# A change to a kernel

A Trainium2 kernel in raw Bass. Each change is traced through the code before it is run; then its result is given, and at the end why.

## The inputs

From the reference program:

~~~python
kernel_name = 'mk_prb_d1_jaxref_r8_01c802'
~~~

The reference program's inputs, by name, type and shape:

~~~text
L0_attn_x: float32 [32, 256, 128]
L0_attn_wq: float32 [128, 1024]
L0_attn_wk: float32 [128, 256]
L0_attn_wv: float32 [128, 256]
L0_attn_wr: float32 [128, 64]
L0_attn_wo: float32 [1024, 128]
L0_ffn_Win: float32 [128, 64]
L0_ffn_bin_: float32 [64]
L0_ffn_W1: float32 [64, 16]
L0_ffn_b1: float32 [64, 16]
L0_ffn_W2: float32 [64, 16]
L0_ffn_b2: float32 [64]
L0_ffn_Wout: float32 [64, 128]
L0_ffn_bout: float32 [128]
~~~

## The kernel

This version passes the check below. Parts that the changes do not touch are left out, as marked.

~~~python
import concourse.bass as bass
from concourse import mybir
from contextlib import ExitStack
import numpy as np
B, N, E = 32, 256, 128
NH, NKV, D, ND = 16, 4, 64, 4
HP = NH // 2
NB = N // 128
F = D // 2
GH = 128 // F
NG = NH // GH
M, INNER = 64, 16
SCALE = float(D) ** -0.5
BIG = 1.0e9
EPS = 1.0e-5
ROUND = 12582912.0
TURN = 6.283185
C_ID, C_TRI, C_BEFORE, C_FREQ, C_COLS = 0, 128, 256, 384, 385
def shape_constants():
    c = np.zeros((128, C_COLS), np.float32)
    row, col = np.arange(128)[:, None], np.arange(128)[None, :]
    c[:, C_ID:C_ID + 128] = row == col
    c[:, C_TRI:C_TRI + 128] = np.where(col > row, -BIG, 0.0)
    c[:, C_BEFORE:C_BEFORE + 128] = row < col
    freq = 1.0 / 10000.0 ** (np.arange(0, D, 2, dtype=np.float64) / D)
    c[:, C_FREQ] = (freq / (2 * np.pi)).astype(np.float32)[np.arange(128) % F]
    return c
def routed_attention_block(nc, x, wq, wk, wv, wr, wo, Win, bin_, W1, b1, W2, b2, Wout, bout, consts, out):
    fp32, bf16 = mybir.dt.float32, mybir.dt.bfloat16
    ALU, ACT, AX = mybir.AluOpType, mybir.ActivationFunctionType, mybir.AxisListType
    ctx = ExitStack()
    with ctx:
        def sb(name, shape, dt=fp32):
            return ctx.enter_context(nc.sbuf_tensor(name, shape, dt))
        def sem(name):
            return ctx.enter_context(nc.semaphore(name))
# ... lines 37 to 79 left out
        smax = sb("smax", [128, NB * NH, 1])
        ssum = sb("ssum", [128, NB * NH, 1])
        wslot = sb("wslot", [128, 2, NB, NH, 2])
        pos_bf = sb("pos_bf", [128, NB * NH, 2], bf16)
        code = sb("code", [64, 2, 2, 2 * N])
        turns = sb("turns", [128, 2, 2 * N])
        whole = sb("whole", [128, 2, 2 * N])
        cs = sb("cs", [128, 2, NG, 2, 2 * N])
        pair_cs = sb("pair_cs", [128, 2, 2, 2 * N])
        prod = sb("prod", [128, 2, 2, 2 * N])
        rot = sb("rot", [128, 2, 2, 2 * N])
        qk = sb("qk", [128, 2, 2, 2, 2 * N])
        neg_s = sb("neg_s", [128, 2, 3, 512])
        neg_max = sb("neg_max", [128, 2, 4])
        expd = sb("expd", [128, 2, 3, 512])
        total = sb("total", [128, 2, 4])
        recip = sb("recip", [128, 2, 4])
        coef = sb("coef", [128, 2, 4])
        sums = sb("sums", [128, 2, 768])
        probs = sb("probs", [128, 2, 384])
        probsT = sb("probsT", [128, 2, 384])
        v_sb = sb("v_sb", [128, 2, NB, NKV * D])
        yT = sb("yT", [128, 2, HP, N])
        sT = sb("sT", [128, 2, 128])
        hT = sb("hT", [128, 4, 128])
        gT = sb("gT", [128, 2, 128])
        part = sb("part", [128, NB, E])
        res = sb("res", [128, 2, NB, E])
        wk_in = prod[:, 0, 0, 0:NKV * D]
        st = expd[:, 0, 0, 0:B * NB * 6].rearrange("p (t c) -> p t c", c=6)
        def pb(name):
            return ctx.enter_context(nc.psum_tensor(name, [128, 512], fp32))
        p_score = [pb(f"p_score{u}") for u in range(3)]
        p_q, p_k, p_misc, p_pt, p_y = (pb(n) for n in ("p_q", "p_k", "p_misc", "p_pt", "p_y"))
        consts_in, weights_in = sem("consts_in"), sem("weights_in")
        x_all_in, norm_step, std_ready = sem("x_all_in"), sem("norm_step"), sem("std_ready")
        norm_sync, weights_made, consts_made = sem("norm_sync"), sem("weights_made"), sem("consts_made")
        zeroed, stats_read = sem("zeroed"), sem("stats_read")
        x_ln_in = [sem("x_ln_in0"), sem("x_ln_in1")]
        x_res_in = [sem("x_res_in0"), sem("x_res_in1")]
        stored = [sem("stored0"), sem("stored1")]
        xn_made, xnT_mm, xnT_made = sem("xn_made"), sem("xnT_mm"), sem("xnT_made")
        logits_mm, logits_made, sT_made = sem("logits_mm"), sem("logits_made"), sem("sT_made")
        route_step, mem_made, slot_made, slot_exp = sem("route_step"), sem("mem_made"), sem("slot_made"), sem("slot_exp")
        diff_made, wslot_made = sem("diff_made"), sem("wslot_made")
        pos_mm, pos_sel, pos_made = sem("pos_mm"), sem("pos_sel"), sem("pos_made")
        code_mm, code_made = sem("code_mm"), sem("code_made")
        v_mm, v_made = sem("v_mm"), sem("v_made")
        turn_mm, turn_made, whole_made = sem("turn_mm"), sem("turn_made"), sem("whole_made")
        frac_made, abs_made, table_made = sem("frac_made"), sem("abs_made"), sem("table_made")
        q_mm, k_mm, q_prod, k_prod = sem("q_mm"), sem("k_mm"), sem("q_prod"), sem("k_prod")
        rot_made = sem("rot_made")
        qk_in = [sem("qk_in0"), sem("qk_in1")]
        first_table_made = sem("first_table_made")
        pair_cs_in = [sem("pair_cs_in0"), sem("pair_cs_in1")]
        score_mm, score_neg, exp_made, slots_added = sem("score_mm"), sem("score_neg"), sem("exp_made"), sem("slots_added")
        coef_step, probs_made, pt_mm, pt_made = sem("coef_step"), sem("probs_made"), sem("pt_mm"), sem("pt_made")
        y_mm, yT_made = sem("y_mm"), sem("yT_made")
        relu_made, g_step = sem("relu_made"), sem("g_step")
        pe_waited, dve_waited = sem("pe_waited"), sem("dve_waited")
        out_mm, out_read, out_made = sem("out_mm"), sem("out_read"), sem("out_made")
        WEIGHT_LOADS = 7 + 6 * NB
        x_tok = x.rearrange("b (n p) e -> p b n e", p=128)
        out_tok = out.rearrange("b (n p) e -> p b n e", p=128)
        def wait(eng, s, value):
            if not (isinstance(value, int) and value <= 0):
                eng.wait_ge(s, value)
        def first(b):
            return isinstance(b, int) and b == 0
        def loads_of(b, par):
            return b * 8 + (16 - 8 * par)
        def body(eng, steps, prologue):
            prologue()
            steps(0, 0, True)
            with eng.Fori(0, (B - 2) // 2) as i:
                steps(i * 2 + 1, 1, True)
                steps(i * 2 + 2, 0, True)
            steps(B - 1, 1, False)
        def lagged(b, k, lag):
            g = k - lag
            if g < 0:
                return b - 1, g + NH, not first(b)
            return b, g, g < NH
        def rotated(b, k, more):
            parts = {NH - 4: [], NH - 3: [(HP, 0), (HP, 1)]}.get(k, [(k // 2 + 2, k % 2)])
            here = [(b, hp, what) for hp, what in parts if hp < HP]
            return here + [(b + 1, hp - HP, what) for hp, what in parts if hp >= HP and more]
        block = ctx.enter_context(nc.Block())
        @block.sync
        def _(sp):
            def load_ln(nb, par):
                wait(sp, xn_made, nb - 1)
                sp.dma_start(x_ln[:, par], x_tok[:, bass.ds(nb, 1)]).then_inc(x_ln_in[par], 16)
            def place(b, hp, par):
                H, r = b * HP + hp, hp % 2
                wait(sp, score_mm, 6 * H - 6)
                if hp == 0:
                    sp.wait_ge(code_made, 2 * b + 2)
                for h in range(2):
                    head = 2 * hp + h
                    c0 = 64 - 64 * h
                    sp.dma_start(qk[c0:c0 + ND, r, :, h, :], code[ND * head:ND * head + ND, par]).then_inc(qk_in[r], 16)
                wait(sp, rot_made, 2 * H + 2)
                for h in range(2):
                    sp.dma_start(qk[64 * h:64 * h + 64, r, :, h, :], rot[64 * h:64 * h + 64, r]).then_inc(qk_in[r], 16)
            def replicate(b, hp, par):
                H, r = b * HP + hp, hp % 2
                wait(sp, k_prod, H - 1)
                if hp == 0:
                    sp.wait_ge(first_table_made, 2 * b + 2)
                if hp == GH // 2:
                    sp.wait_ge(table_made, 2 * b + 2)
                for h in range(2):
                    rows = cs[64 * (hp % 2) + F * h:64 * (hp % 2) + F * h + F, par, hp // 2]
                    for half in range(2):
                        to = 64 * h + F * half
                        sp.dma_start(pair_cs[to:to + F, r], rows).then_inc(pair_cs_in[r], 16)
            def prologue():
                sp.dma_start(cst[:, :], consts).then_inc(consts_in, 16)
                stage = cs[:, :, :, :, :].rearrange("p q a b c -> p (q a b c)").rearrange("p (t n e) -> p t n e", t=B, n=NB)
# ... lines 200 to 206 left out
                sp.dma_start(win_sb[:, :], Win).then_inc(weights_in, 16)
                sp.dma_start(bout_sb[:, :], bout.rearrange("(o e) -> o e", o=1).broadcast_to([128, E])).then_inc(weights_in, 16)
                col = lambda v: v.rearrange("(m o) -> m o", o=1)
                for blk in range(NB):
# ... lines 211 to 225 left out
            def steps(b, par, more):
                for k in range(NH):
                    if k == 0 and more:
                        load_ln(b + 1, 1 - par)
                    if k == NH - 1:
                        if not first(b):
                            sp.wait_ge(out_made, b)
                            sp.dma_start(out_tok[:, bass.ds(b - 1, 1)], res[:, 1 - par]).then_inc(stored[1 - par], 16)
                        if more:
                            if not first(b):
                                sp.wait_ge(stored[1 - par], loads_of(b - 1, 1 - par))
                            sp.dma_start(x_res[:, 1 - par], x_tok[:, bass.ds(b + 1, 1)]).then_inc(x_res_in[1 - par], 16)
                    if k % 2 == 1:
                        ahead = (k + 5) // 2
                        if ahead < HP:
                            replicate(b, ahead, par)
                        elif more and ahead > HP:
                            replicate(b + 1, ahead - HP, 1 - par)
                        now = (k + 3) // 2
                        if now < HP:
                            place(b, now, par)
                        elif more:
                            place(b + 1, now - HP, 1 - par)
                    if k == NH - 4 and more:
                        replicate(b + 1, 0, 1 - par)
# ... lines 251 to 256 left out
        def _(pe):
            mm = nc.tensor.matmul
            def transpose_x(nb, par):
                pe.wait_ge(xn_made, nb + 1)
                wait(pe, out_read, nb - 2)
                for blk in range(NB):
                    last = nc.tensor.transpose(p_misc[:, 128 * blk:128 * blk + 128], xn[:, blk, :], ident)
                last.then_inc(xnT_mm, 1)
            def logits(nb, par):
                pe.wait_ge(xnT_made, nb + 1)
                for blk in range(NB):
                    mm(p_misc[:, 64 * blk:64 * blk + 64], xnT[:, par, 128 * blk:128 * blk + 128], wr_sb[:, :],
                       start=True, stop=True)
                for blk in range(NB):
                    last = mm(p_misc[64 * blk:64 * blk + 64, 128:256], win_sb[:, :],
                              xnT[:, par, 128 * blk:128 * blk + 128], start=True, stop=True)
                last.then_inc(logits_mm, 1)
            def values(nb, par):
                pe.wait_ge(logits_made, nb + 1)
                pe.wait_ge(sT_made, nb + 1)
                for blk in range(NB):
                    last = mm(p_misc[:, 256 * blk:256 * blk + 256], xnT[:, par, 128 * blk:128 * blk + 128],
                              wv_sb[:, :], start=True, stop=True)
                last.then_inc(v_mm, 1)
            def positions(nb, par):
                pe.wait_ge(mem_made, nb + 1)
                pe.wait_ge(v_made, nb + 1)
                m = mem_bf[:, :, :].rearrange("p (n h) d -> p n (h d)", n=NB)
                mm(p_misc[:, 0:64], before_bf[:, :], m[:, 0], start=True, stop=True)
                mm(p_misc[:, 64:128], ones_bf[:, :], m[:, 0], start=True, stop=False)
                mm(p_misc[:, 64:128], before_bf[:, :], m[:, 1], start=False, stop=True).then_inc(pos_mm, 1)
            def codes(nb, par):
                pe.wait_ge(slot_made, nb + 1)
                pe.wait_ge(pos_sel, nb + 1)
                pe.sem_inc(pe_waited, 1)
                for s in range(2):
                    for blk in range(NB):
                        at = 256 * s + 128 * blk
                        last = nc.tensor.transpose(p_misc[0:64, at:at + 128], slot[:, s, NH * blk:NH * blk + NH, :].rearrange("p h d -> p (h d)"), ident)
                last.then_inc(code_mm, 1)
            def turn(nb, t):
                if t == 0:
                    pe.wait_ge(pos_made, nb + 1)
                    pe.wait_ge(code_made, 2 * nb + 2)
                wait(pe, turn_made, NG * nb + t)
                for s in range(2):
                    for blk in range(NB):
                        at = 256 * s + 128 * blk
                        for h in range(GH):
                            one = pos_bf[:, NH * blk + GH * t + h, s:s + 1].broadcast_to([128, F])
                            last = mm(p_misc[F * h:F * h + F, at:at + 128], one, ident_bf[:, :], start=True, stop=True)
                last.then_inc(turn_mm, 1)
            def project_q(b, hp, par):
                pe.wait_ge(xnT_made, b + 1)
                wait(pe, q_prod, b * HP + hp)
                mm(p_q[:, 0:256], wq_sb[:, 128 * hp:128 * hp + 128], xnT[:, par], start=True, stop=True)
                mm(p_q[:, 256:512], wq_rot[:, 128 * hp:128 * hp + 128], xnT[:, par], start=True, stop=True).then_inc(q_mm, 1)
            def project_k(b, hp, par):
                wait(pe, k_prod, b * HP + hp)
                kv = hp // 2
                mm(p_k[:, 0:256], wk_two[:, kv].rearrange("p a d -> p (a d)"), xnT[:, par], start=True, stop=True)
                mm(p_k[:, 256:512], wk_rot[:, kv].rearrange("p a d -> p (a d)"), xnT[:, par],
                   start=True, stop=True).then_inc(k_mm, 1)
            def scores(b, g):
                G, h, r = b * NH + g, g % 2, (g // 2) % 2
                H_in_ring = b * (HP // 2) + g // 4
                if h == 0:
                    pe.wait_ge(qk_in[r], 64 * H_in_ring + 64)
                q, key = qk[:, r, 0, h, :], qk[:, r, 1, h, :].rearrange("p (t j) -> p t j", t=2)
                wait(pe, score_neg, 3 * G - 2)
                for s in range(2):
                    last = mm(p_score[0][:, 256 * s:256 * s + 256], q[:, 256 * s:256 * s + 128], key[:, :, 0:128],
# ... lines 329 to 333 left out
            def transpose_probs(b, g):
                G = b * NH + g
                pe.wait_ge(probs_made, G + 1)
                wait(pe, pt_made, G)
                for j in range(3):
                    last = nc.tensor.transpose(p_pt[:, 128 * j:128 * j + 128], probs[:, g % 2, 128 * j:128 * j + 128], ident)
                last.then_inc(pt_mm, 1)
            def mix_values(b, g, par):
                G, h, kv = b * NH + g, g % 2, g // (NH // NKV)
                pe.wait_ge(pt_made, G + 1)
                pe.wait_ge(v_made, b + 1)
                if h == 0:
                    wait(pe, yT_made, b * HP + g // 2)
                rows, vs = slice(64 * h, 64 * h + 64), slice(D * kv, D * kv + D)
                mm(p_y[rows, 0:256], v_sb[:, par, 0, vs], probsT[:, g % 2, 0:256], start=True, stop=False)
                mm(p_y[rows, 128:256], v_sb[:, par, 1, vs], probsT[:, g % 2, 256:384], start=False, stop=True).then_inc(y_mm, 1)
            def project_out(b, par, blk):
                pe.wait_ge(yT_made, HP * b + HP)
                pe.wait_ge(g_step, INNER * (b + 1))
                o = p_misc[:, 128 * blk:128 * blk + 128]
                for hp in range(HP):
                    mm(o, yT[:, par, hp, 128 * blk:128 * blk + 128], wo_sb[:, hp, :], start=(hp == 0), stop=False)
                mm(o, gT[:, par, :], wout_sb[:, blk, :], start=False, stop=True).then_inc(out_mm, 1)
# ... lines 357 to 372 left out
            def steps(b, par, more):
                for k in range(NH + (0 if more else 4)):
                    if k < NH:
                        scores(b, k)
                    lb, g, there = lagged(b, k, 3)
                    if there:
                        transpose_probs(lb, g)
                    lb, g, there = lagged(b, k, 4)
                    if there:
                        mix_values(lb, g, par if k >= 4 else 1 - par)
                    if k < NH and k % 2 == 1:
                        hp = (k + 5) // 2
                        if hp < HP:
                            project_q(b, hp, par)
                        elif more and hp != HP + 1:
                            project_q(b + 1, hp - HP, 1 - par)
                    if more and k == NH - 2:
                        project_q(b + 1, 1, 1 - par)
                    if k < NH and k % 4 == 0:
                        hp = k // 2 + 2
                        if hp < HP:
                            project_k(b, hp, par)
                        elif more:
                            project_k(b + 1, 0, 1 - par)
                    if more and k == 0:
                        transpose_x(b + 1, 1 - par)
                    if more and k == 1:
                        logits(b + 1, 1 - par)
                    if more and k == 2:
                        values(b + 1, 1 - par)
                    if more and k == 3:
                        positions(b + 1, 1 - par)
                    if more and k == 5:
                        codes(b + 1, 1 - par)
                    if more and 6 <= k < 6 + NG:
                        turn(b + 1, k - 6)
                    if k == 11 and not first(b):
                        if more:
                            pe.wait_ge(turn_made, NG * (b + 2))
                        else:
                            pe.wait_ge(out_read, b - 1)
                        project_out(b - 1, 1 - par, 0)
                    if k == 12 and not first(b):
                        project_out(b - 1, 1 - par, 1)
# ... lines 417 to 421 left out
        def _(act):
            fn = nc.scalar.activation
            def keep_xT(nb, par):
                act.wait_ge(xnT_mm, nb + 1)
                wait(act, q_mm, HP * (nb - 1))
                fn(xnT[:, par], p_misc[:, 0:256], ACT.Copy).then_inc(xnT_made, 1)
            def keep_logits(nb, par):
                act.wait_ge(logits_mm, nb + 1)
                wait(act, wslot_made, nb)
                wait(act, relu_made, INNER * (nb - 1))
                fn(lg[:, :, :].rearrange("p a d -> p (a d)"), p_misc[:, 0:128], ACT.Copy).then_inc(logits_made, 1)
                fn(sT[:, par], p_misc[:, 128:256], ACT.Identity, bias=bin_sb[:, 0:1]).then_inc(sT_made, 1)
            def keep_values(nb, par):
                act.wait_ge(v_mm, nb + 1)
                wait(act, y_mm, NH * (nb - 1))
                fn(v_sb[:, par].rearrange("p n d -> p (n d)"), p_misc[:, :], ACT.Copy).then_inc(v_made, 1)
            def slot_exps(nb):
                act.wait_ge(diff_made, nb + 1)
                wait(act, wslot_made, nb)
                fn(se[:, :, :], sv[:, :, :], ACT.Exp).then_inc(slot_exp, 1)
            def keep_codes(nb, par):
                act.wait_ge(code_mm, nb + 1)
                for r in range(2):
                    wait(act, qk_in[r], 64 * (HP // 2) * (nb - 1))
                fn(code[:, par, 0, :], p_misc[0:64, :], ACT.Copy, scale=-1.0, bias=1.0).then_inc(code_made, 1)
                fn(code[:, par, 1, :], p_misc[0:64, :], ACT.Copy, scale=-BIG).then_inc(code_made, 1)
            def keep_turns(nb, t):
                act.wait_ge(turn_mm, NG * nb + t + 1)
                wait(act, frac_made, NG * nb + t - 1)
                fn(turns[:, t % 2], p_misc[:, :], ACT.Copy, scale=cst[:, C_FREQ:C_FREQ + 1]).then_inc(turn_made, 1)
            def trig(nb, par):
                act.wait_ge(abs_made, NG * (nb + 1))
                for groups, done in ((slice(0, 1), first_table_made), (slice(1, NG), table_made)):
                    cos, sin = cs[:, par, groups, 0, :], cs[:, par, groups, 1, :]
                    fn(cos, cos, ACT.Sin, bias=quarter[:, 0:1], scale=-TURN).then_inc(done, 1)
                    fn(sin, sin, ACT.Sin, scale=TURN).then_inc(done, 1)
            def relus(b, par, js):
                for j in js:
                    act.wait_ge(sT_made, b + 1)
                    wait(act, g_step, INNER * b + j - 3)
                    fn(hT[:, j % 4], sT[:, par], ACT.Relu, bias=b1_sb[:, j:j + 1], scale=w1_sb[:, j:j + 1]).then_inc(relu_made, 1)
            def exps(b, g):
                G, r = b * NH + g, g % 2
                act.wait_ge(score_neg, 3 * G + 1)
                wait(act, slots_added, 2 * G - 3)
                wait(act, probs_made, G - 1)
                for s in range(2):
                    last = fn(expd[:, r, 0, 256 * s:256 * s + 256], neg_s[:, r, 0, 256 * s:256 * s + 256], ACT.Exp,
                              bias=neg_max[:, r, s:s + 1], scale=-1.0, accum_out=total[:, r, s:s + 1])
                last.then_inc(exp_made, 1)
                wait(act, slots_added, 2 * G - 2)
                for s in range(2):
                    act.wait_ge(score_neg, 3 * G + 2 + s)
                    fn(expd[:, r, 1 + s, :], neg_s[:, r, 1 + s, :], ACT.Exp, bias=neg_max[:, r, 2 + s:3 + s], scale=-1.0,
                       accum_out=total[:, r, 2 + s:3 + s]).then_inc(exp_made, 1)
            def keep_probsT(b, g):
                G = b * NH + g
                act.wait_ge(pt_mm, G + 1)
                wait(act, y_mm, G - 1)
                fn(probsT[:, g % 2], p_pt[:, 0:384], ACT.Copy).then_inc(pt_made, 1)
            def keep_yT(b, hp, par):
                act.wait_ge(y_mm, 2 * (b * HP + hp) + 2)
                if hp == 0:
                    wait(act, out_mm, NB * (b - 1))
                fn(yT[:, par, hp], p_y[:, 0:256], ACT.Copy).then_inc(yT_made, 1)
            def prologue():
                act.wait_ge(norm_sync, 1)
                fn(vc[:, :], vb[:, :], ACT.Sqrt, bias=eps[:, 0:1]).then_inc(std_ready, 1)
                keep_xT(0, 0)
                keep_logits(0, 0)
                keep_values(0, 0)
                slot_exps(0)
                keep_codes(0, 0)
                for t in range(NG):
                    keep_turns(0, t)
                trig(0, 0)
            def steps(b, par, more):
                for k in range(NH + (0 if more else 4)):
                    if more and k == 5:
                        slot_exps(b + 1)
                    if more and k == 12:
                        trig(b + 1, 1 - par)
                    lb, g, there = lagged(b, k, 1)
                    if there:
                        exps(lb, g)
                    lb, g, there = lagged(b, k, 3)
                    if there:
                        keep_probsT(lb, g)
                    lb, g, there = lagged(b, k, 4)
                    if there and g % 2 == 1:
                        keep_yT(lb, g // 2, par if k >= 4 else 1 - par)
                    if 2 <= k < 2 + INNER // 2:
                        relus(b, par, range(2 * (k - 2), 2 * (k - 2) + 2))
                    if not more:
                        continue
                    if k == 0:
                        keep_xT(b + 1, 1 - par)
                    if k == 1:
                        keep_logits(b + 1, 1 - par)
                    if k == 2:
                        keep_values(b + 1, 1 - par)
                    if k == 5:
                        keep_codes(b + 1, 1 - par)
                    if 6 <= k < 6 + NG:
                        keep_turns(b + 1, k - 6)
            body(act, steps, prologue)
        @block.vector
        def _(dve):
            tt, ts, stt = nc.vector.tensor_tensor, nc.vector.tensor_scalar, nc.vector.scalar_tensor_tensor
            lgv = lg[:, :, :]
            def norm(nb, par):
                dve.wait_ge(x_ln_in[par], loads_of(nb, par))
                wait(dve, xnT_mm, nb)
                for blk in range(NB):
                    t = nb * NB + blk
                    last = ts(xn[:, blk, :], x_ln[:, par, blk, :], mean[:, bass.ds(t, 1)], rstd[:, bass.ds(t, 1)],
                              ALU.subtract, ALU.mult)
                last.then_inc(xn_made, 1)
            def route(nb, par, stage):
                if stage == 0:
                    dve.wait_ge(logits_made, nb + 1)
                    wait(dve, pos_mm, nb)
                    wait(dve, code_mm, nb)
                elif stage == 11:
                    dve.wait_ge(slot_exp, nb + 1)
                elif stage == 14:
                    dve.wait_ge(pos_mm, nb + 1)
                elif stage == 15:
                    dve.wait_ge(pos_sel, nb + 1)
                else:
                    dve.wait_ge(route_step, 12 * nb + (stage if stage <= 10 else stage - 1))
                l = lambda a, b_: lgv[:, :, a:b_]
                if stage == 0:
                    tt(ge0[:, :, :], l(0, 1).broadcast_to([128, NB * NH, 3]), l(1, 4), ALU.is_ge)
                    tt(ge1[:, :, :], l(1, 2).broadcast_to([128, NB * NH, 2]), l(2, 4), ALU.is_ge)
                    tt(ge2[:, :, :], l(2, 3), l(3, 4), ALU.is_ge).then_inc(route_step, 1)
                elif stage == 1:
                    tt(win[:, :, 0:1], ge0[:, :, 0:1], ge0[:, :, 1:2], ALU.add)
                    tt(win[:, :, 1:2], ge1[:, :, 0:1], ge1[:, :, 1:2], ALU.add)
                    tt(win[:, :, 2:4], ge0[:, :, 1:3], ge1[:, :, :], ALU.add).then_inc(route_step, 1)
                elif stage == 2:
                    tt(win[:, :, 0:1], win[:, :, 0:1], ge0[:, :, 2:3], ALU.add)
                    tt(win[:, :, 1:2], win[:, :, 1:2], ge0[:, :, 0:1], ALU.subtract)
                    tt(win[:, :, 2:3], win[:, :, 2:3], ge2[:, :, :], ALU.subtract)
                    tt(win[:, :, 3:4], win[:, :, 3:4], ge2[:, :, :], ALU.add).then_inc(route_step, 1)
                elif stage == 3:
                    for n, (op, bound) in enumerate(((ALU.is_ge, 2.0), (ALU.is_ge, 1.0), (ALU.is_le, 0.0), (ALU.is_le, 1.0))):
                        last = ts(mem[:, :, n:n + 1], win[:, :, n:n + 1], bound, None, op)
                    last.then_inc(route_step, 1)
                elif stage == 4:
                    nc.vector.tensor_copy(mem_bf[:, :, :], mem[:, :, :]).then_inc(mem_made, 1)
                    nc.vector.tensor_copy(slot[:, 0, :, 0:1], mem[:, :, 0:1])
                    tt(slot[:, 0, :, 1:2], mem[:, :, 1:2], mem[:, :, 0:1], ALU.is_gt)
                    tt(low[:, :, :], mem[:, :, 0:1], mem[:, :, 1:2], ALU.add).then_inc(route_step, 1)
                elif stage == 5:
                    tt(slot[:, 0, :, 2:3], mem[:, :, 2:3], low[:, :, :], ALU.is_gt).then_inc(route_step, 1)
                elif stage == 6:
                    tt(slot[:, 1], mem[:, :, :], slot[:, 0], ALU.subtract).then_inc(route_step, 1)
                elif stage == 7:
                    tt(sel[:, :, 0, :], slot[:, 0], lgv, ALU.mult).then_inc(slot_made, 1)
                    tt(sel[:, :, 1, :], slot[:, 1], lgv, ALU.mult).then_inc(route_step, 1)
                elif stage == 8:
                    nc.vector.tensor_reduce(sv[:, :, :], sel[:, :, :, :], AX.X, ALU.add).then_inc(route_step, 1)
                elif stage == 9:
                    tt(smax[:, :, :], sv[:, :, 0:1], sv[:, :, 1:2], ALU.max).then_inc(route_step, 1)
                elif stage == 10:
                    tt(sv[:, :, :], sv[:, :, :], smax[:, :, :].broadcast_to([128, NB * NH, 2]), ALU.subtract).then_inc(diff_made, 1)
                elif stage == 11:
                    tt(ssum[:, :, :], se[:, :, 0:1], se[:, :, 1:2], ALU.add).then_inc(route_step, 1)
                elif stage == 12:
                    nc.vector.reciprocal(ssum[:, :, :], ssum[:, :, :]).then_inc(route_step, 1)
                elif stage == 13:
                    w = wslot[:, par].rearrange("p n h s -> p (n h) s")
                    tt(w, se[:, :, :], ssum[:, :, :].broadcast_to([128, NB * NH, 2]), ALU.mult).then_inc(wslot_made, 1)
                elif stage == 14:
                    pos = p_misc[:, 0:128].rearrange("p (a d) -> p a d", d=ND)
                    tt(sel[:, :, 0, :], pos, slot[:, 0], ALU.mult)
                    tt(sel[:, :, 1, :], pos, slot[:, 1], ALU.mult).then_inc(pos_sel, 1)
                elif stage == 15:
                    with nc.allow_low_precision(reason="positions are integers below 256, exact in bf16"):
                        nc.vector.tensor_reduce(pos_bf[:, :, :], sel[:, :, :, :], AX.X, ALU.add).then_inc(pos_made, 1)
            def rounds(nb, t):
                dve.wait_ge(turn_made, NG * nb + t + 1)
                wait(dve, frac_made, NG * nb + t - 1)
                ts(whole[:, t % 2], turns[:, t % 2], ROUND, -ROUND, ALU.add, ALU.add).then_inc(whole_made, 1)
            def absolutes(nb, par, t):
                dve.wait_ge(frac_made, NG * nb + t + 1)
                stt(cs[:, par, t, 0, :], cs[:, par, t, 1, :], -1.0, cs[:, par, t, 1, :], ALU.mult, ALU.max).then_inc(abs_made, 1)
            def rotate(b, hp, what):
                H = b * HP + hp
                dve.wait_ge(pair_cs_in[hp % 2], 64 * (b * (HP // 2) + hp // 2 + 1))
                table = pair_cs[:, hp % 2].rearrange("p c (s i) -> p c s i", s=2)
                if what == 0:
                    dve.wait_ge(q_mm, H + 1)
                else:
                    dve.wait_ge(k_mm, b * (HP // 2) + hp // 2 + 1)
                wait(dve, rot_made, 2 * H - 1 + what)
                bank, prod_done = ((p_q, q_prod), (p_k, k_prod))[what]
                for c in range(2):
                    last = tt(prod[:, what, c].rearrange("p (s i) -> p s i", s=2),
                              bank[:, 256 * c:256 * c + 256].rearrange("p (o i) -> p o i", o=1).broadcast_to([128, 2, N]),
                              table[:, c], ALU.mult)
                last.then_inc(prod_done, 1)
            def negate(b, g, unit):
                G, r = b * NH + g, g % 2
                ttr = nc.vector.tensor_tensor_reduce
                dve.wait_ge(score_mm, 3 * G + 1 + unit)
                wait(dve, exp_made, 3 * G - 5 + unit)
                dve.sem_inc(dve_waited, 1)
                if unit == 0:
                    for s in range(2):
                        cols = slice(256 * s, 256 * s + 256)
                        last = ttr(out=neg_s[:, r, 0, cols], in0=p_score[0][:, cols], in1=causal0[:, :, :].rearrange("p t j -> p (t j)"),
                                   scale=-SCALE, scalar=3.0e38, op0=ALU.add, op1=ALU.min, accum_out=neg_max[:, r, s:s + 1])
                else:
                    last = ttr(out=neg_s[:, r, unit, :], in0=p_score[unit][:, :], in1=causal1[:, :, :].rearrange("p t j -> p (t j)"),
                               scale=-SCALE, scalar=3.0e38, op0=ALU.add, op1=ALU.min,
                               accum_out=neg_max[:, r, 1 + unit:2 + unit])
                last.then_inc(score_neg, 1)
            def invert(b, g):
                dve.wait_ge(exp_made, 3 * (b * NH + g) + 3)
                nc.vector.reciprocal(recip[:, g % 2], total[:, g % 2]).then_inc(coef_step, 1)
            def weigh(b, g, par):
                dve.wait_ge(coef_step, 4 * (b * NH + g) + 1)
                tt(coef[:, g % 2].rearrange("p (n s) -> p n s", n=NB), wslot[:, par, :, g, :],
                   recip[:, g % 2].rearrange("p (n s) -> p n s", n=NB), ALU.mult).then_inc(coef_step, 1)
            def combine_low(b, g):
                G, r = b * NH + g, g % 2
                dve.wait_ge(coef_step, 4 * G + 2)
                dve.wait_ge(slots_added, 2 * G + 2)
                wait(dve, pt_mm, G - 1)
                ts(probs[:, r, 0:128], sums[:, r, 0:128], coef[:, r, 0:1], None, ALU.mult).then_inc(coef_step, 1)
                ts(probs[:, r, 128:384], sums[:, r, 256:512], coef[:, r, 2:3], None, ALU.mult).then_inc(coef_step, 1)
            def combine_high(b, g):
                G, r = b * NH + g, g % 2
                p0, p1 = probs[:, r, 0:128], probs[:, r, 128:384]
                dve.wait_ge(coef_step, 4 * G + 4)
                stt(p0, sums[:, r, 128:256], coef[:, r, 1:2], p0, ALU.mult, ALU.add)
                stt(p1, sums[:, r, 512:768], coef[:, r, 3:4], p1, ALU.mult, ALU.add).then_inc(probs_made, 1)
            def gate(b, par, j):
                dve.wait_ge(relu_made, INNER * b + j + 1)
                if j == 0:
                    wait(dve, out_mm, NB * (b - 1))
                    ts(gT[:, par], hT[:, 0], w2_sb[:, 0:1], b2_sb[:, 0:1], ALU.mult, ALU.add).then_inc(g_step, 1)
                else:
                    dve.wait_ge(g_step, INNER * b + j)
                    stt(gT[:, par], hT[:, j % 4], w2_sb[:, j:j + 1], gT[:, par], ALU.mult, ALU.add).then_inc(g_step, 1)
            def add_residual(b, par):
                dve.wait_ge(out_mm, NB * (b + 1))
                dve.wait_ge(x_res_in[par], loads_of(b, par))
                tt(part[:, :, :], p_misc[:, 0:256].rearrange("p (n e) -> p n e", n=NB), x_res[:, par], ALU.add).then_inc(out_read, 1)
            def add_bias(b, par):
                dve.wait_ge(out_read, b + 1)
                for blk in range(NB):
                    last = tt(res[:, par, blk, :], part[:, blk, :], bout_sb[:, :], ALU.add)
                last.then_inc(out_made, 1)
            def prologue():
# ... lines 679 to 699 left out
                def step(ins):
                    c[0] += 1
                    ins.then_inc(norm_step, 1)
                    dve.wait_ge(norm_step, c[0])
                me, m2e, mo, m2o = st[:, :, 1], st[:, :, 2], st[:, :, 4], st[:, :, 5]
                tt(va[:, :], me, mo, ALU.subtract)
                step(tt(vb[:, :], m2e, m2o, ALU.add))
                step(tt(va[:, :], va[:, :], va[:, :], ALU.mult))
                step(tt(mean[:, :], me, mo, ALU.add))
                step(ts(mean[:, :], mean[:, :], 0.5, None, ALU.mult))
                step(stt(va[:, :], va[:, :], E / 4.0, vb[:, :], ALU.mult, ALU.add))
                ts(vb[:, :], va[:, :], 1.0 / E, None, ALU.mult).then_inc(norm_sync, 1)
                dve.wait_ge(norm_sync, 1)
                step(ts(va[:, :], vb[:, :], EPS, None, ALU.add))
                dve.wait_ge(std_ready, 1)
                step(nc.vector.reciprocal(rstd[:, :], vc[:, :]))
                step(tt(vb[:, :], rstd[:, :], rstd[:, :], ALU.mult))
                step(tt(vb[:, :], vb[:, :], va[:, :], ALU.mult))
                step(ts(vb[:, :], vb[:, :], -0.5, 1.5, ALU.mult, ALU.add))
                step(tt(rstd[:, :], rstd[:, :], vb[:, :], ALU.mult))
                norm(0, 0)
                for stage in (*range(11), 14, 15, 11, 12, 13):
# ... lines 722 to 732 left out
            ROUTE = {2: (0, 1, 2, 3, 4), 3: (5, 6, 7, 8, 9), 4: (10, 14, 15), 5: (11, 12, 13)}
            def between(b, par, more, k, point):
                if 3 <= k < 3 + INNER // 2 and point in (1, 3):
                    gate(b, par, 2 * (k - 3) + point // 2)
                if k == 13 and not first(b):
                    if point == 0:
                        add_residual(b - 1, 1 - par)
                    if point == 2:
                        add_bias(b - 1, 1 - par)
                if more:
                    if k == 0 and point == 4:
                        norm(b + 1, 1 - par)
                    stages = ROUTE.get(k, ())
                    if point < len(stages):
                        route(b + 1, 1 - par, stages[point])
                    if 7 <= k < 7 + NG and point == 2:
                        rounds(b + 1, k - 7)
                    if 8 <= k < 8 + NG and point == 4:
                        absolutes(b + 1, 1 - par, k - 8)
            def steps(b, par, more):
                for k in range(NH + (0 if more else 2)):
                    lb, g, there = lagged(b, k, 2)
                    lpar = par if k >= 2 else 1 - par
                    if there:
                        invert(lb, g)
                    if k < NH:
                        negate(b, k, 0)
                    if there:
                        weigh(lb, g, lpar)
                    if k < NH:
                        negate(b, k, 1)
                        between(b, par, more, k, 0)
                        negate(b, k, 2)
                        between(b, par, more, k, 1)
                        for rb, hp, what in rotated(b, k, more):
                            rotate(rb, hp, what)
                        between(b, par, more, k, 2)
                    if there:
                        combine_low(lb, g)
                    if k < NH:
                        between(b, par, more, k, 3)
                    if there:
                        combine_high(lb, g)
                    if k < NH:
                        between(b, par, more, k, 4)
            body(dve, steps, prologue)
            add_residual(B - 1, (B - 1) % 2)
            add_bias(B - 1, (B - 1) % 2)
        @block.gpsimd
        def _(pool):
            tt = nc.gpsimd.tensor_tensor
            def part_turns(nb, par, t):
                pool.wait_ge(whole_made, NG * nb + t + 1)
                wait(pool, k_prod, HP * (nb - 1))
                tt(cs[:, par, t, 1, :], turns[:, t % 2], whole[:, t % 2], ALU.subtract).then_inc(frac_made, 1)
            def add_rotated(b, hp, what):
                H, r = b * HP + hp, hp % 2
                wait(pool, qk_in[r], 64 * (b * (HP // 2) + hp // 2))
                pool.wait_ge((q_prod, k_prod)[what], H + 1)
                tt(rot[:, r, what], prod[:, what, 0], prod[:, what, 1], ALU.add).then_inc(rot_made, 1)
            def add_slots(b, g):
                G, r = b * NH + g, g % 2
                pool.wait_ge(exp_made, 3 * G + 1)
                wait(pool, probs_made, G - 1)
                e = expd[:, r, 0].rearrange("p (s t j) -> p s t j", s=2, t=2)
                tt(sums[:, r, 0:256].rearrange("p (s j) -> p s j", s=2), e[:, :, 0], e[:, :, 1], ALU.add).then_inc(slots_added, 1)
                pool.wait_ge(exp_made, 3 * G + 3)
                tt(sums[:, r, 256:768].rearrange("p (s j) -> p s j", s=2), expd[:, r, 1:3, 0:256], expd[:, r, 1:3, 256:512],
                   ALU.add).then_inc(slots_added, 1)
            def prologue():
                nc.gpsimd.memset(wout_sb[:, :, :], 0.0).then_inc(zeroed, 1)
                nc.gpsimd.memset(qk[:, :, :, :, :], 0.0).then_inc(zeroed, 1)
                pool.wait_ge(weights_in, 16 * WEIGHT_LOADS)
                halves = lambda t: t.rearrange("p (h c f) -> p h c f", c=2, f=F)
                q_from, q_to = halves(wq_sb[:, :]), halves(wq_rot[:, :])
                nc.gpsimd.tensor_scalar(q_to[:, :, 0], q_from[:, :, 1], -1.0, None, ALU.mult).then_inc(weights_made, 1)
                nc.gpsimd.tensor_copy(q_to[:, :, 1], q_from[:, :, 0]).then_inc(weights_made, 1)
                k_from = halves(wk_in)
                both = lambda v: v.rearrange("p h (o f) -> p h o f", o=1).broadcast_to([128, NKV, 2, v.shape[-1]])
                nc.gpsimd.tensor_copy(wk_two[:, :, :, :], both(wk_in.rearrange("p (h d) -> p h d", h=NKV))).then_inc(weights_made, 1)
                nc.gpsimd.tensor_scalar(wk_rot[:, :, :, 0:F], both(k_from[:, :, 1]), -1.0, None, ALU.mult).then_inc(weights_made, 1)
                nc.gpsimd.tensor_copy(wk_rot[:, :, :, F:D], both(k_from[:, :, 0])).then_inc(weights_made, 1)
                for t in range(NG):
                    part_turns(0, 0, t)
                add_rotated(0, 0, 0)
                add_rotated(0, 0, 1)
                add_rotated(0, 1, 0)
                add_rotated(0, 1, 1)
            def steps(b, par, more):
                for k in range(NH + (0 if more else 1)):
                    lb, g, there = lagged(b, k, 1)
                    if there:
                        add_slots(lb, g)
                    if k < NH:
                        for rb, hp, what in rotated(b, k, more):
                            add_rotated(rb, hp, what)
                    if more and 7 <= k < 7 + NG:
                        part_turns(b + 1, 1 - par, k - 7)
            body(pool, steps, prologue)
_INS = ["L0_attn_x", "L0_attn_wq", "L0_attn_wk", "L0_attn_wv", "L0_attn_wr", "L0_attn_wo", "L0_ffn_Win", "L0_ffn_bin_",
        "L0_ffn_W1", "L0_ffn_b1", "L0_ffn_W2", "L0_ffn_b2", "L0_ffn_Wout", "L0_ffn_bout"]
def kernel(**inputs):
    import numpy as _np
# ... lines 836 to 840 left out
    for name in _INS:
        a = _np.ascontiguousarray(inputs[name])
        arrays[f"in_{name}_dram"] = a
        args.append(nc.dram_tensor(f"in_{name}_dram", a.shape, _mybir.dt.from_np(a.dtype), kind="ExternalInput").ap())
    arrays["shape_constants"] = shape_constants()
    args.append(nc.dram_tensor("shape_constants", (128, C_COLS), _mybir.dt.float32, kind="ExternalInput").ap())
    args.append(nc.dram_tensor("out_0_dram", (B, N, E), _mybir.dt.float32, kind="ExternalOutput").ap())
# ... lines 848 to 851 left out
~~~

## The check

Each version is built for the chip and then run in the instruction-level simulator with its race detector on. The run must end, and the outputs must be finite and agree with the reference within bounds. A version can fail by a data race, a semaphore race, a deadlock, NaN or inf, wrong values, a read of memory that it has not written, or a refusal by the build. The simulator fills memory that was never written with NaN and refuses most reads of bytes that still belong to an earlier tile. The race detector takes semaphore waits and drains, with what follows from them, as order. Queue order serves between TensorE's matmuls and transposes, except in the row-tile case below; on another engine it does not order a compute instruction's write after an earlier compute instruction's read, whatever the distance. It also counts as data races, when nothing orders them, two engines on one PSUM bank and 32-partition quadrant, reads included; two matmuls from different row tiles of one tiling mode into one bank and quadrant; and two Pool instructions in which different Q7 cores both read or both write the same 16 partitions, the cores being counted from each operand's start partition. A wait on an engine's compute instruction covers its earlier compute instructions. Most reads of SBUF or PSUM bytes last written under another tensor's name are refused, padding included.

## Change 1, to the kernel above

~~~diff
--- before.py
+++ after.py
@@ -89,6 +89,7 @@
         prod = sb("prod", [128, 2, 2, 2 * N])
         rot = sb("rot", [128, 2, 2, 2 * N])
         qk = sb("qk", [128, 2, 2, 2, 2 * N])
+        k_half = sb("k_half", [128, N])
         neg_s = sb("neg_s", [128, 2, 3, 512])
         neg_max = sb("neg_max", [128, 2, 4])
         expd = sb("expd", [128, 2, 3, 512])
@@ -131,6 +132,8 @@
         rot_made = sem("rot_made")
         qk_in = [sem("qk_in0"), sem("qk_in1")]
         first_table_made = sem("first_table_made")
+        low_made = sem("low_made")
+        k_kept, k_sin = sem("k_kept"), sem("k_sin")
         pair_cs_in = [sem("pair_cs_in0"), sem("pair_cs_in1")]
         score_mm, score_neg, exp_made, slots_added = sem("score_mm"), sem("score_neg"), sem("exp_made"), sem("slots_added")
         coef_step, probs_made, pt_mm, pt_made = sem("coef_step"), sem("probs_made"), sem("pt_mm"), sem("pt_made")
@@ -184,7 +187,7 @@
                     sp.dma_start(qk[64 * h:64 * h + 64, r, :, h, :], rot[64 * h:64 * h + 64, r]).then_inc(qk_in[r], 16)
             def replicate(b, hp, par):
                 H, r = b * HP + hp, hp % 2
-                wait(sp, k_prod, H - 1)
+                wait(sp, rot_made, 2 * H - 2)
                 if hp == 0:
                     sp.wait_ge(first_table_made, 2 * b + 2)
                 if hp == GH // 2:
@@ -313,6 +316,7 @@
                 mm(p_q[:, 256:512], wq_rot[:, 128 * hp:128 * hp + 128], xnT[:, par], start=True, stop=True).then_inc(q_mm, 1)
             def project_k(b, hp, par):
                 wait(pe, k_prod, b * HP + hp)
+                wait(pe, k_kept, b * (HP // 2) + hp // 2)
                 kv = hp // 2
                 mm(p_k[:, 0:256], wk_two[:, kv].rearrange("p a d -> p (a d)"), xnT[:, par], start=True, stop=True)
                 mm(p_k[:, 256:512], wk_rot[:, kv].rearrange("p a d -> p (a d)"), xnT[:, par],
@@ -479,6 +483,17 @@
                 act.wait_ge(pt_mm, G + 1)
                 wait(act, y_mm, G - 1)
                 fn(probsT[:, g % 2], p_pt[:, 0:384], ACT.Copy).then_inc(pt_made, 1)
+            def scale_low(b, g):
+                G, r = b * NH + g, g % 2
+                act.wait_ge(coef_step, 2 * G + 2)
+                act.wait_ge(slots_added, 2 * G + 2)
+                wait(act, pt_mm, G - 1)
+                fn(probs[:, r, 0:128], sums[:, r, 0:128], ACT.Copy, scale=coef[:, r, 0:1]).then_inc(low_made, 1)
+                fn(probs[:, r, 128:384], sums[:, r, 256:512], ACT.Copy, scale=coef[:, r, 2:3]).then_inc(low_made, 1)
+            def keep_k_half(b, hp):
+                act.wait_ge(k_mm, b * (HP // 2) + hp // 2 + 1)
+                wait(act, k_sin, b * HP + hp)
+                fn(k_half[:, :], p_k[:, 256:512], ACT.Copy).then_inc(k_kept, 1)
             def keep_yT(b, hp, par):
                 act.wait_ge(y_mm, 2 * (b * HP + hp) + 2)
                 if hp == 0:
@@ -495,6 +510,7 @@
                 for t in range(NG):
                     keep_turns(0, t)
                 trig(0, 0)
+                keep_k_half(0, 0)
             def steps(b, par, more):
                 for k in range(NH + (0 if more else 4)):
                     if more and k == 5:
@@ -504,12 +520,21 @@
                     lb, g, there = lagged(b, k, 1)
                     if there:
                         exps(lb, g)
+                    lb, g, there = lagged(b, k, 2)
+                    if there:
+                        scale_low(lb, g)
                     lb, g, there = lagged(b, k, 3)
                     if there:
                         keep_probsT(lb, g)
                     lb, g, there = lagged(b, k, 4)
                     if there and g % 2 == 1:
                         keep_yT(lb, g // 2, par if k >= 4 else 1 - par)
+                    if k < NH and k % 4 == 0:
+                        hp = k // 2 + 2
+                        if hp < HP:
+                            keep_k_half(b, hp)
+                        elif more:
+                            keep_k_half(b + 1, 0)
                     if 2 <= k < 2 + INNER // 2:
                         relus(b, par, range(2 * (k - 2), 2 * (k - 2) + 2))
                     if not more:
@@ -615,9 +640,10 @@
                     dve.wait_ge(q_mm, H + 1)
                 else:
                     dve.wait_ge(k_mm, b * (HP // 2) + hp // 2 + 1)
+                    dve.wait_ge(k_kept, b * (HP // 2) + hp // 2 + 1)
                 wait(dve, rot_made, 2 * H - 1 + what)
                 bank, prod_done = ((p_q, q_prod), (p_k, k_prod))[what]
-                for c in range(2):
+                for c in range(2 - what):
                     last = tt(prod[:, what, c].rearrange("p (s i) -> p s i", s=2),
                               bank[:, 256 * c:256 * c + 256].rearrange("p (o i) -> p o i", o=1).broadcast_to([128, 2, N]),
                               table[:, c], ALU.mult)
@@ -642,20 +668,13 @@
                 dve.wait_ge(exp_made, 3 * (b * NH + g) + 3)
                 nc.vector.reciprocal(recip[:, g % 2], total[:, g % 2]).then_inc(coef_step, 1)
             def weigh(b, g, par):
-                dve.wait_ge(coef_step, 4 * (b * NH + g) + 1)
+                dve.wait_ge(coef_step, 2 * (b * NH + g) + 1)
                 tt(coef[:, g % 2].rearrange("p (n s) -> p n s", n=NB), wslot[:, par, :, g, :],
                    recip[:, g % 2].rearrange("p (n s) -> p n s", n=NB), ALU.mult).then_inc(coef_step, 1)
-            def combine_low(b, g):
-                G, r = b * NH + g, g % 2
-                dve.wait_ge(coef_step, 4 * G + 2)
-                dve.wait_ge(slots_added, 2 * G + 2)
-                wait(dve, pt_mm, G - 1)
-                ts(probs[:, r, 0:128], sums[:, r, 0:128], coef[:, r, 0:1], None, ALU.mult).then_inc(coef_step, 1)
-                ts(probs[:, r, 128:384], sums[:, r, 256:512], coef[:, r, 2:3], None, ALU.mult).then_inc(coef_step, 1)
-            def combine_high(b, g):
+            def combine(b, g):
                 G, r = b * NH + g, g % 2
                 p0, p1 = probs[:, r, 0:128], probs[:, r, 128:384]
-                dve.wait_ge(coef_step, 4 * G + 4)
+                dve.wait_ge(low_made, 2 * G + 2)
                 stt(p0, sums[:, r, 128:256], coef[:, r, 1:2], p0, ALU.mult, ALU.add)
                 stt(p1, sums[:, r, 512:768], coef[:, r, 3:4], p1, ALU.mult, ALU.add).then_inc(probs_made, 1)
             def gate(b, par, j):
@@ -767,12 +786,9 @@
                         for rb, hp, what in rotated(b, k, more):
                             rotate(rb, hp, what)
                         between(b, par, more, k, 2)
-                    if there:
-                        combine_low(lb, g)
-                    if k < NH:
                         between(b, par, more, k, 3)
                     if there:
-                        combine_high(lb, g)
+                        combine(lb, g)
                     if k < NH:
                         between(b, par, more, k, 4)
             body(dve, steps, prologue)
@@ -788,8 +804,18 @@
             def add_rotated(b, hp, what):
                 H, r = b * HP + hp, hp % 2
                 wait(pool, qk_in[r], 64 * (b * (HP // 2) + hp // 2))
+                if what == 1:
+                    pool.wait_ge(k_sin, H + 1)
                 pool.wait_ge((q_prod, k_prod)[what], H + 1)
                 tt(rot[:, r, what], prod[:, what, 0], prod[:, what, 1], ALU.add).then_inc(rot_made, 1)
+            def multiply_k_half(b, hp):
+                H = b * HP + hp
+                pool.wait_ge(k_kept, b * (HP // 2) + hp // 2 + 1)
+                pool.wait_ge(pair_cs_in[hp % 2], 64 * (b * (HP // 2) + hp // 2 + 1))
+                wait(pool, rot_made, 2 * H)
+                tt(prod[:, 1, 1].rearrange("p (s i) -> p s i", s=2),
+                   k_half[:, :].rearrange("p (o i) -> p o i", o=1).broadcast_to([128, 2, N]),
+                   pair_cs[:, hp % 2, 1].rearrange("p (s i) -> p s i", s=2), ALU.mult).then_inc(k_sin, 1)
             def add_slots(b, g):
                 G, r = b * NH + g, g % 2
                 pool.wait_ge(exp_made, 3 * G + 1)
@@ -814,12 +840,15 @@
                 nc.gpsimd.tensor_copy(wk_rot[:, :, :, F:D], both(k_from[:, :, 0])).then_inc(weights_made, 1)
                 for t in range(NG):
                     part_turns(0, 0, t)
-                add_rotated(0, 0, 0)
-                add_rotated(0, 0, 1)
-                add_rotated(0, 1, 0)
-                add_rotated(0, 1, 1)
+                for hp in range(2):
+                    multiply_k_half(0, hp)
+                    add_rotated(0, hp, 0)
+                    add_rotated(0, hp, 1)
             def steps(b, par, more):
                 for k in range(NH + (0 if more else 1)):
+                    for rb, hp, what in rotated(b, k, more) if k < NH else ():
+                        if what == 1:
+                            multiply_k_half(rb, hp)
                     lb, g, there = lagged(b, k, 1)
                     if there:
                         add_slots(lb, g)
~~~

### Trace

**Step 1. The hunks in order.**
1. New SBUF `k_half` [128, 256] fp32, 1 KiB per partition.
2. New semaphores `low_made`, `k_kept`, `k_sin`.
3. `replicate`: the wait becomes `rot_made` 2H-2 instead of `k_prod` H-1; it guards `pair_cs[r]`.
4. `project_k`: an added wait on `k_kept`; it guards bank `p_k`.
5. ScalarE gains `scale_low` (`sums`, `coef`, `probs`) and `keep_k_half` (`p_k[:, 256:512]` to `k_half`).
6. ScalarE steps call both; the prologue calls `keep_k_half(0, 0)`.
7. `rotate`: waits `k_kept`; for what=1 only c=0 is multiplied.
8. `weigh` counts 2 per head; `combine_low` is gone; `combine` waits `low_made`.
9. DVE steps: `combine` comes after `between` point 3.
10. Pool: `multiply_k_half`, a `k_sin` wait in `add_rotated`, new prologue order, and a multiply at the head of odd steps.

The left-out lines include the PE prologue and part of the DVE prologue, of the SP prologue and of `scores`; nothing is guessed about them. The SBUF total cannot be formed, and the growth is 1 KiB.

**Step 2. Counts of `coef_step` and `low_made`.** Per head G, `invert` and `weigh` add one each. G=0: `weigh` waits 1, `scale_low` waits 2. G=17: 35 and 36. Last, G=511: 1023 and 1024. `scale_low` adds two to `low_made`, and `combine` waits 2G+2, so both writes of `probs` are complete. Each semaphore has one incrementing engine, and none is cleared. The counts agree.

**Step 3. Does `combine` lose order with its removed waits?** Gone from DVE are `coef_step` 4G+2, `slots_added` 2G+2 and `pt_mm` G-1. ScalarE takes equivalents before its Copies: `act.wait_ge(coef_step, 2 * G + 2)`, `act.wait_ge(slots_added, 2 * G + 2)`, `wait(act, pt_mm, G - 1)`. DVE then waits `low_made`, so `sums`, `coef` and the transpose two heads back are covered transitively.

Slot reuse: `weigh(G)` overwrites `coef[r]`, read by ScalarE and by `combine` of G-2. `exps(G)` waits `probs_made` G-1, which is the end of `combine(G-2)`, and `invert(G)` waits `exp_made` 3G+3. That also covers `recip`, `total` and, through the same wait in `add_slots`, `sums`. Closed by `wait(act, probs_made, G - 1)`.

**Step 4. Did other DVE work lean on the removed `coef_step` self-waits?** The old wait 4G+4 covered everything issued before `combine_low`. Now `weigh` waits on `invert`, covering the whole previous step, and `combine` covers up to `weigh`. Pairs inside one step have their own waits: route stages wait `route_step`, `pos_sel`, `slot_exp` or `pos_mm`; stage 14 overwrites `sel`, whose stage-8 reader was waited on by stage 9; `gate` waits `g_step`; `add_bias` waits `out_read`; `rotate` waits `rot_made`. `wslot[par]` is rewritten at step 5 and was last read by the older block's `weigh(15)` at step 1, which lies behind `low_made`. No pair is left open.

**Step 5. Bank `p_k`.** ScalarE reads columns 256:512 and DVE 0:256 of the same bank in all quadrants, which the Trainium skill's PSUM page calls a collision even between two reads. For hp=2, b=0: `k_mm` reaches 2, ScalarE reads and sets `k_kept` to 2, and DVE waits 0*4+1+1=2 for hp=2 and hp=3 alike. The next `project_k(hp=4)` waits `k_prod` 4 and `k_kept` 2, so both readers are finished before PE writes, and ScalarE's next read needs `k_mm` 3. Block change, hp=0 of b+1: `k_prod` 8(b+1), `k_kept` 4(b+1). Closed by `dve.wait_ge(k_kept, ...)` and `wait(pe, k_kept, ...)`.

**Step 6. `k_half` and `prod[:, 1, 1]`.** ScalarE writes `k_half` before any read: Pool waits `k_kept`. For hp=4 the overwrite waits `k_sin` 4, that is, multiplies of hp 0 to 3. Both hp of a pair share kv=hp//2, so the half holds the right keys. `prod[:, 1, 1]` is rewritten after `rot_made` 2H, which includes the previous what=1 add (number 2H); `add_rotated` reads it after `k_sin` H+1. Those are semaphore waits within Pool, as the GPSIMD page of the Trainium skill demands for data crossing cores; here all operands start at partition 0. Pool touches only SBUF. The 3-D shapes match, [128, 2, 256], with a zero-step broadcast in an input. The `wk_in` alias is `prod[:, 0, 0]`, other bytes of the same tensor.

**Step 7. `pair_cs` reuse.** `replicate(hp)` overwrites what hp-2 read. `rot_made` 2H-2 counts both adds of H-2, and the second follows `q_prod`, `k_prod` and `k_sin`. So no read remains, and `pair_cs_in[r]` cannot take new increments while Pool or DVE still waits for the old 64. For H=3: 4. The old `k_prod` would not have covered Pool's read; the new wait does.

**Step 8. Can the queues block one another?** SP: `replicate(3)` at k=1 needs `rot_made` 4, which `place(1)` already needed. At k=12 `replicate(b+1, 0)` needs 16(b+1)-2; `place(7)` at k=11 waited for 16(b+1). `replicate(0, 2)` would need only 2.

Pool, k=1: multiply hp=2 needs ScalarE's step 0 `keep_k_half(2)`. That step needs `scale_low` of the previous block's head 14, whose `add_slots` ran at Pool step 15. k=5 needs ScalarE step 4, with `scale_low(2)` and `add_slots(2)` from Pool step 3. k=13 needs step 12, whose `trig` needs `absolutes` of DVE step 11, and SP's k=12 replication. Every dependency goes to an earlier step.

ScalarE: step k's `scale_low(k-2)` needs DVE's `weigh` in step k, after `negate(k, 0)` and hence PE `scores(k)`. DVE's step k-1 needs only relus of step k-2, stage 11 needs `slot_exps`, issued at the head of step 5, and `combine(k-3)` needs `scale_low` of step k-1. PE step 12 `project_k` needs DVE step 11's `k_prod`. PE step 1 `logits` needs `keep_xT` at the end of ScalarE step 0, which only needs DVE's step 0. No circle appears.

**Step 9. Ends.** Prologue: `keep_k_half(0, 0)` waits `k_mm` 1; `project_k` runs at step 0 with hp=2, so hp=0 belongs to the left-out PE prologue. Pool's `multiply_k_half(0, 1)` waits its own `rot_made` 2 after the two adds of hp 0. Last block: k=12 gives hp=8 with more false, so nothing is kept; `rotated` returns nothing at k=13 to 15. `scale_low` covers heads 14 and 15 at k=16 and 17, as DVE's two extra steps do. In `combine`, `lb` and `g` are not overwritten by the inner loop's `rb`, `hp`.

**Step 10. Legality and arithmetic.** Copy with a [128, 1] scale already serves `keep_turns`. Low half times `coef`, then the two `stt` adds, gives the old formula; the rotation's sine product merely moves engines, still fp32.

**Step 11. Weighing.** No fault was found. The riskiest new access is ScalarE's read of `p_k[:, 256:512]` beside DVE's read of the same bank, closed by `dve.wait_ge(k_kept, b * (HP // 2) + hp // 2 + 1)`. What remains uncertain is the left-out prologue order. The forecast is a pass.

Verdict before the run: it passes the check (chance of passing: 88 in 100).

### Result

The version passed the check.

## Why change 1 passed

A near version failed with a data race:

~~~text
PsumBankConflict: PSUM bank conflict (core 0): DVE READ(p_k) and the earlier Activation READ(p_k) both use PSUM bank 4, partitions 0-31, and nothing orders them: the earlier instruction is Activation instruction #17 and engine DVE is only synchronized with Activation instructions through #14.
Prior Instruction I-2880 : ACT Activation wait:S[k_mm]>=1 out=[dt.float32@k_half_set:[[256, 128], [1, 256]]] in=[dt.float32@p_k_set+256:[[512, 128], [1, 256]], 0, 1, 0] func=ActivationFunctionType.Copy  update:S[k_kept]++1
[cut]
~~~

From that version to this one:

~~~diff
--- before.py
+++ after.py
@@ -641,4 +641,5 @@
                 else:
                     dve.wait_ge(k_mm, b * (HP // 2) + hp // 2 + 1)
+                    dve.wait_ge(k_kept, b * (HP // 2) + hp // 2 + 1)
                 wait(dve, rot_made, 2 * H - 1 + what)
                 bank, prod_done = ((p_q, q_prod), (p_k, k_prod))[what]
~~~

The change gives bank `p_k` a second reader. `keep_k_half` copies `p_k[:, 256:512]` on ScalarE, while `rotate` with what=1 still multiplies `p_k[:, 0:256]` on DVE. The columns are disjoint, but bank and partitions are the same. The check's rule, reads included, counts two unordered engines there as a race, and the Trainium skill's PSUM page reports that read beside read raises a collision.

Both readers wait on the same `k_mm` count, so that wait orders neither after the other. The order comes from `dve.wait_ge(k_kept, b * (HP // 2) + hp // 2 + 1)`: 1 for hp 0 and 1 of block 0, 2 for hp 2 and 3. `k_kept` rises only when the ScalarE copy completes.

The near version lacks just that line. Its message names the Activation read that waits `S[k_mm]>=1` and updates `k_kept`, which is the prologue's `keep_k_half(0, 0)`, and a DVE read of bank 4, with DVE synchronised only through Activation #14 while the copy is #17. The DVE instruction is cut off; likely it is `rotate(0, 0, 1)`. The kernel before the change had, in its printed lines, only DVE reading `p_k`, so it needed no such wait. A chip run of the near version is not run.

The trace in hindsight. The forecast was right, and step 5 decided it: it names the shared bank and the closing wait, and the near run confirms that hazard.

Step 8 has false words. "Every dependency goes to an earlier step": Pool's `add_slots(k-1)` waits for `exps(k-1)`, issued in the same step k, and `add_rotated` waits for `q_prod` or `k_prod` of the same DVE step. "DVE's step k-1 needs only relus of step k-2": `invert` also waits `exp_made`, route stage 0 `logits_made`, `rotate` `k_kept`. "which only needs DVE's step 0": `keep_xT` waits `xnT_mm` from PE and `q_mm`. No circle follows from these.

Step 9 rested on the left-out PE prologue; the pass settles that doubt for the simulator.

To carry over. When a change gives a PSUM bank and 32-partition quadrant a second reading engine, check that a completion wait orders the two readers themselves; a shared wait on the producing matmul does not, even for disjoint columns.
